# A change to a kernel

A Trainium2 kernel in raw Bass. Each change is traced through the code before it is run; then its result is given, and at the end why.

## The inputs

The reference program's inputs, by name, type and shape:

~~~text
x: float32 [4, 256, 256]
itok_BxS_13_99985: int32 [4, 256]
ctx_2048: float32 [4, 256, 256]
itok_BxS_0_1023: int32 [4, 256]
mask_BxSx4224_bf0: bool [4, 256, 528]
L0_ffn_gate_w: float32 [256, 768]
L0_ffn_up_w: float32 [256, 768]
L0_ffn_down_w: float32 [768, 256]
L0_ffn_gate_scale: float32 [768]
L0_ffn_up_scale: float32 [768]
L0_ffn_down_scale: float32 [256]
L1_ffn_w1: float32 [704, 256]
L1_ffn_w2: float32 [256, 704]
L1_ffn_w3: float32 [704, 256]
L2_xattn_wq: float32 [256, 256]
L2_xattn_wk: float32 [256, 256]
L2_xattn_wv: float32 [256, 256]
L2_xattn_wo: float32 [256, 256]
L2_ffn_gate_w: float32 [1024, 256]
L2_ffn_gate_b: float32 [1024]
L2_ffn_val_w: float32 [1024, 256]
L2_ffn_val_b: float32 [1024]
L2_ffn_out_w: float32 [256, 1024]
L2_ffn_out_b: float32 [256]
L3_xattn_W_kvc: float32 [256, 64]
L3_xattn_W_dq: float32 [256, 96]
L3_xattn_W_uq: float32 [96, 2048]
L3_xattn_W_qr: float32 [96, 1024]
L3_xattn_W_uk: float32 [64, 2048]
L3_xattn_W_kr: float32 [64, 64]
L3_xattn_W_uv: float32 [64, 2048]
L3_xattn_W_o: float32 [2048, 256]
L3_ffn_gate_w: float32 [256, 64]
L3_ffn_gate_proj_w: float32 [64, 256, 96]
L3_ffn_up_proj_w: float32 [64, 256, 96]
L3_ffn_down_proj_w: float32 [64, 96, 256]
~~~

## The kernel

This version passes the check below. Parts that the changes do not touch are left out, as marked.

~~~python
from contextlib import ExitStack
import numpy as np
import concourse.bass as bass
from concourse import mybir
F32 = mybir.dt.float32
F32R = mybir.dt.float32r
BF16 = mybir.dt.bfloat16
F16 = mybir.dt.float16
FP8 = mybir.dt.float8e4
I32 = mybir.dt.int32
U32 = mybir.dt.uint32
ALU = mybir.AluOpType
ACT = mybir.ActivationFunctionType
AX = mybir.AxisListType
P = 128
NT = 8
D = 256
EPS = 1e-5
MAGIC = 12582912.0
HALF = 1536.0
MAGIC_HALF = MAGIC + 0x6600
FAR = -float(2.0 ** 100)
E7 = 64
CAP = 192
FIRST, LAST = 4, 62
LOWS = 5
ROW = 288
# ... lines 28 to 33 stand in the diff
WN = (("w1", 1408, 704 * 256), ("w3", 1408, 704 * 256), ("w2", 1536, 704 * 256), ("g2", 2048, 1 << 18),
      ("v2", 2048, 1 << 18), ("o2", 2048, 1 << 18))
def expert(n):
    shift = FIRST + E7 - LAST
    return n if n < FIRST else n + shift - FIRST if n < LAST else n - LAST + FIRST
class Count:
    def __init__(self, sem, base):
        self.sem, self.base = sem, base
    def at(self, n):
        return self.sem, self.base + n
class Signals:
    def __init__(self, nc, ctx):
        self.nc, self.ctx = nc, ctx
        self.sems, self.value = {}, {}
# ... lines 48 to 56 left out
class Room:
    def __init__(self, nc, at):
        self.nc, self.at = nc, at
# ... lines 60 to 72 left out
def memory(nc, ctx, m):
    m.B = [ctx.enter_context(nc.psum_tensor(f"bank{i}", [P, 512], F32)) for i in range(8)]
# ... lines 75 to 78 left out
    m.X = a("X", [P, NT, D])
    hn = a.at
    m.HN = a("HN", [P, NT, D])
    m.ident, m.ones, m.before = [a(n, [P, P]) for n in ("ident", "ones", "before")]
# ... lines 83 to 85 left out
    m.mv = a("mv", [P, NT, 2])
    m.ve, m.rs, m.sh, m.idf, m.segf = [a(n, [P, NT]) for n in ("ve", "rs", "sh", "idf", "segf")]
    m.zt = a("zt", [P, ROW])
    m.place = a("place", [P, NT])
# ... lines 90 to 96 stand in the diff
    m.rsum = a("rsum", [P, 12])
# ... lines 98 to 102 left out
    rest = a.at
    a = Room(nc, rest)
# ... lines 105 to 110 stand in the diff
    m.CN = a("CN", [P, NT, D])
    m.CT = a("CT", [P, 4, 2, D])
    after_context = a.at
    m.w0 = a("w0", [P, 3, 1536], F32R)
# ... lines 115 to 118 left out
    m.w0raw = a("w0raw", [P, 3, 1536])
    m.w0q = a("w0q", [P, 3, 1536], FP8)
    m.sl = [a(f"sl{i}", [P, 512]) for i in range(2)]
    m.u0 = [a(f"u0{i}", [P, 2, 512]) for i in range(2)]
    m.u0h, m.u0l = [[a(f"u0{n}{i}", [P, 2, 512], F32R) for i in range(2)] for n in "hl"]
# ... lines 124 to 128 left out
    m.hh, m.hl = [a("h" + n, [P, 4, 512], F32R) for n in "hl"]
# ... lines 130 to 177 left out
    a.at = al.at
# ... lines 179 to 182 left out
    m.iota = a("iota", [P, 256])
# ... lines 184 to 187 left out
    top = a.at
# ... lines 189 to 237 left out
    m.top7, m.fit7 = a("top7", [1, 1]), a("fit7", [1, 1], I32)
# ... lines 239 to 261 left out
    assert a.at <= top + 5120
    a = Room(nc, rest)
    m.rw7 = [a(f"rw7{i}", [P, NT, 2, D]) for i in range(2)]
    assert a.at <= rest + 7 * 5120
# ... lines 266 to 271 stand in the diff
    f.mx, f.mc, f.rc, f.dg, f.du = [al(f"{tag}x{i}", [P, NT]) for i in range(5)]
    f.hmx, f.hmc, f.hrc, f.dh = [al(f"{tag}y{i}", [P, NT]) for i in range(4)]
    f.xf = [ax(f"{tag}xf{i}", [P, D]) for i in range(3)]
# ... lines 275 to 282 left out
def mm3(T, out, lh, ll, rh, rl, first, last, **kw):
    T.matmul(out, lh, rh, start=first, stop=False, **kw)
    T.matmul(out, lh, rl, start=False, stop=False, **kw)
    return T.matmul(out, ll, rh, start=False, stop=last, **kw)
def low_half(a, n):
    return a.bitcast(BF16).rearrange("p (n two) -> p n two", two=2)[:, 0:n, 0]
class Norm:
    def __init__(self, nc, m, sig, turned=True, rows=None, width=1.0, shifted=0):
# ... lines 291 to 296 stand in the diff
    def vector_stats(self, t, x):
        V, m = self.nc.vector, self.m
        V.wait_ge(*x)
        V.bn_stats(m.st[:, t, :], m.X[:, t, :]).then_inc(self.bn.sem, 1)
        V.wait_ge(*self.bn.at(t + 1))
        V.bn_aggr(m.mv[:, t, :], m.st[:, t, :]).then_inc(self.mv.sem, 1)
    def vector_var(self, g):
        V, m = self.nc.vector, self.m
        p = slice(2 * g, 2 * g + 2)
        V.wait_ge(*self.mv.at(2 * g + 2))
        V.tensor_scalar(m.ve[:, p], m.mv[:, p, 1], EPS, self.width, ALU.add, ALU.mult).then_inc(self.var.sem, 1)
    def gpsimd_rstd(self, g):
        G, m = self.nc.gpsimd, self.m
        p = slice(2 * g, 2 * g + 2)
        G.wait_ge(*self.var.at(g + 1))
        G.tensor_tensor(m.rs[:, p], m.ve[:, p], m.neghalf[:], ALU.pow).then_inc(self.rstd.sem, 1)
    def vector_apply(self, g):
        V, m = self.nc.vector, self.m
        V.wait_ge(*self.rstd.at(g + 1))
# ... lines 316 to 321 stand in the diff
            G.wait_ge(*self.rstd.at(g + 1))
            G.tensor_scalar(m.sh[:, t:t + 1], m.mv[:, t, 0:1], m.rs[:, t:t + 1], -1.0, ALU.mult,
                            ALU.mult).then_inc(self.shift.sem, 1)
        for t in (2 * g, 2 * g + 1):
            G.wait_ge(*self.shift.at(t + 1))
            G.tensor_scalar(self.rows[:, t, :], m.X[:, t, :], m.rs[:, t:t + 1], m.sh[:, t:t + 1], ALU.mult,
# ... lines 328 to 334 stand in the diff
            for j in range(2):
                i = T.transpose(m.B[g % 2][:, c * 256 + j * 128:c * 256 + j * 128 + 128],
                                m.HN[:, 2 * g + j, c * 128:c * 128 + 128], m.ident[:])
        i.then_inc(self.tr.sem, 1)
    def scalar_high(self, g):
        A, m = self.nc.scalar, self.m
        A.wait_ge(*self.tr.at(g + 1))
        A.copy(m.HTh[:, :, 256 * g:256 * g + 256],
               m.B[g % 2][:].rearrange("p (c n) -> p c n", c=2)).then_inc(self.hth.sem, 1)
    def vector_low(self, g):
        V, m = self.nc.vector, self.m
        w = slice(256 * g, 256 * g + 256)
        V.wait_ge(*self.hth.at(g + 1))
        V.tensor_tensor(m.HTl[:, :, w], m.B[g % 2][:].rearrange("p (c n) -> p c n", c=2),
                        m.HTh[:, :, w].bitcast(F32), ALU.subtract).then_inc(self.htl.sem, 1)
    def vector_rest(self, x):
        self.vector_stats(7, x(7))
        self.vector_var(3)
        self.vector_low(2)
        self.vector_apply(3)
    def gpsimd(self):
# ... lines 356 to 364 stand in the diff
    def sync():
# ... lines 366 to 373 stand in the diff
            S.dma_start(m.w0raw[:, k, :], io["w0"][:, k, :]).then_inc(m.ld_w0[k].sem, 16)
# ... lines 375 to 377 left out
        S.wait_ge(*m.const.at(6))
        for e in range(expert(FIRST), E7, 8):
            n = min(8, E7 - e)
            S.dma_start(m.buf_in[e * CAP:(e + n) * CAP, :].rearrange("(p r) n -> p r n", r=2 * n),
                        m.zt[0:96, :].unsqueeze(1).to_broadcast([96, 2 * n, ROW])).then_inc(m.zeroed.sem, 16)
    def gpsimd():
        G, c = nc.gpsimd, m.const
        G.memset(m.ident[:], 0.0).then_inc(c.sem, 1)
        G.wait_ge(*c.at(1))
        G.affine_select(out=m.ident[:], in_=m.ident[:], compare_op=ALU.not_equal, fill=1.0, base=0,
                        pattern=[[-1, P]], channel_multiplier=1).then_inc(c.sem, 1)
        G.memset(m.neghalf[:], -0.5).then_inc(c.sem, 1)
        G.memset(m.ones[:], 1.0).then_inc(c.sem, 1)
        G.memset(m.zt[:, 0:BASE], 0.0).then_inc(c.sem, 1)
        G.memset(m.zt[:, BASE:ROW], float(NONE)).then_inc(c.sem, 1)
        G.iota(m.placei[:], pattern=[[2, NT]], base=0, channel_multiplier=2 * NT).then_inc(c.sem, 1)
        G.wait_ge(*c.at(7))
# ... lines 395 to 404 stand in the diff
    done = m.xfinal = lambda t: x.at(16 * (t // 4) + 12 + t % 4 + 1)
    nxt = m.next_norm = Norm(nc, m, sig)
    up, gate, hid, hidh, hidl, down = [sig(n, 16) for n in ("up", "gate", "hid", "hid_hi", "hid_lo", "down")]
    em = sig("token_masks", 8)
    m.cth, m.ctl = sig("ctxT_hi", 4), sig("ctxT_lo", 4)
    w0q, m.w0r = sig("w0_fp8", 3), sig("w0", 3)
    def bank(k, f):
        return 2 + (2 * k + f) % 4
    def tensor_up(k):
        n, e = divmod(k, 4)
        if e == 0:
            T.wait_ge(*norm.htl.at(2 * n + 2))
# ... lines 417 to 455 left out
                nxt.tensor_turn(1)
# ... lines 457 to 462 stand in the diff
                norm.scalar_high(1)
        for k in range(8):
            for f in range(2):
                A.wait_ge(*up.at(2 * k + f + 1))
                A.activation(m.sl[f][:], B[bank(k, f)][:], ACT.Silu).then_inc(gate.sem, 1)
                A.wait_ge(*hid.at(2 * k + f + 1))
                A.copy(m.u0h[k % 2][:, f, :], m.u0[k % 2][:, f, :]).then_inc(hidh.sem, 1)
# ... lines 470 to 472 left out
            if k in (1, 3, 5):
                A.wait_ge(*w0q.at(k // 2 + 1))
# ... lines 475 to 478 left out
    def vector_masks():
# ... lines 480 to 489 left out
    def vector_add(k, banks=(0, 1)):
# ... lines 491 to 502 left out
    def vector_stats(t):
        norm.vector_stats(t, m.ld_x[t // 2].at(16))
        if t % 2:
            norm.vector_var(t // 2)
# ... lines 507 to 557 left out
    def gpsimd():
        norm.gpsimd()
        for k in range(8):
            for f in range(2):
                G.wait_ge(*hidh.at(2 * k + f + 1))
                G.tensor_tensor(m.u0l[k % 2][:, f, :], m.u0[k % 2][:, f, :], m.u0h[k % 2][:, f, :].bitcast(F32),
                                ALU.subtract).then_inc(hidl.sem, 1)
# ... lines 565 to 571 stand in the diff
    norm = m.next_norm
    x = m.x = sig("x", 8)
    m.xfinal = lambda t: x.at(t + 1)
    done = m.xfinal
    m.norm = norm
    nxt = m.next_norm = Norm(nc, m, sig, False, width=32.0)
    up, gate, hid, hidh, hidl = [sig(n, 12) for n in ("up", "gate", "hid", "hid_hi", "hid_lo")]
    part, down, scaled = sig("down_part", 10), sig("down", 8), sig("down_scaled", 8)
# ... lines 580 to 586 stand in the diff
    down_bank = (0, 1, 6, 7)
    m.l0f_scaled = scaled
    def sync_load(k):
        name, cols, _ = WN[k]
# ... lines 591 to 597 stand in the diff
        S.dma_start(m.xraw[:], io["w4"]).then_inc(m.w4ld.sem, 16)
    def tensor_up(k):
        n, i6 = divmod(k, 6)
        bg, bu = 2 + 2 * (k % 2), 3 + 2 * (k % 2)
        if i6 == 0:
            T.wait_ge(*norm.htl.at(2 * n + 2))
        if k == 0:
            T.wait_ge(*m.w0r.at(3))
        if k >= 2:
            T.wait_ge(*hid.at(k - 1))
        c6 = slice(i6 * 128, i6 * 128 + 128)
        w = slice(n * 512, n * 512 + 512)
        for bank, wt in ((bg, gwv), (bu, uwv)):
# ... lines 611 to 633 left out
    def tensor():
        for k in range(15):
            if 1 <= k < 12:
                tensor_up(k)
            if k in (1, 2):
                norm.tensor_turn(k + 1)
            if k >= 3:
                tensor_down(k - 3)
    def scalar():
        A.wait_ge(*m.ld_scale.at(48))
        A.wait_ge(*m.ld_ctx.at(16))
        for k in range(12):
            A.wait_ge(*up.at(k + 1))
            A.activation(m.sg0[k % 2][:], B[2 + 2 * (k % 2)][:], ACT.Silu,
                         scale=m.gs[:, k % 6:k % 6 + 1]).then_inc(gate.sem, 1)
# ... lines 649 to 708 left out
    m.gpsimd_add, m.l0f_up = gpsimd_add, tensor_up
    return {"tensor": tensor, "scalar": scalar, "vector": vector, "gpsimd": gpsimd, "sync": sync}
def l1x(nc, io, m, sig):
    T, V, A, G, S, B = nc.tensor, nc.vector, nc.scalar, nc.gpsimd, nc.sync, m.B
    norm, prev = m.next_norm, m.xfinal
    x = m.x = sig("x", NT)
    done = m.xfinal = lambda t: x.at(t + 1)
    nxt = m.next_norm = Norm(nc, m, sig, False)
# ... lines 717 to 739 left out
        S.dma_start(m.iota[:], io["iota"].partition_broadcast(P)).then_inc(m.tabld.sem, 16)
# ... lines 741 to 786 left out
        t, heads = pair(k)
# ... lines 788 to 805 left out
        t, heads = pair(k)
# ... lines 807 to 877 left out
        t, heads = pair(k)
# ... lines 879 to 959 left out
    T, V, A, G, S, B = nc.tensor, nc.vector, nc.scalar, nc.gpsimd, nc.sync, m.B
    nh, nk = hid // 2, (hid + 127) // 128
    norm, prev = m.next_norm, m.xfinal
    x = m.x_of[hid] = sig("x", NT)
    done = m.xfinal = lambda t: x.at(t + 1)
    nxt = m.next_norm = Norm(nc, m, sig, shifted=6)
# ... lines 966 to 972 left out
    up, gate, hd = [sig(n, 2 * NT) for n in ("up", "gate", "hid_p" if bias else "hid")]
# ... lines 974 to 1017 left out
        pb, hl = B[6][:].bitcast(BF16), low_half(f.h[t % 3][:], hid)
# ... lines 1019 to 1048 left out
    def scalar_gate(t):
        if t % 2 == 0:
            A.wait_ge(*dg.at(t // 2 + 1))
        for c2 in range(2):
            A.wait_ge(*up.at(2 * t + c2 + 1))
            A.activation(f.sg[c2][:], B[2 + 2 * c2][:, 0:nh], ACT.Silu, scale=f.dg[:, t:t + 1]).then_inc(gate.sem, 1)
# ... lines 1055 to 1121 left out
    def vector_add(t):
        V.wait_ge(*dm.at(t + 1))
        V.wait_ge(*dh.at(t + 1))
        if bias:
            V.wait_ge(*xb.at(t + 1))
        V.scalar_tensor_tensor(m.X[:, t, :], B[7][:, 0:D], f.dh[:, t:t + 1], m.X[:, t, :], ALU.mult,
                               ALU.add).then_inc(x.sem, 1)
# ... lines 1129 to 1193 left out
    parts = {"tensor": tensor, "scalar": scalar, "vector": vector, "gpsimd": gpsimd}
# ... lines 1195 to 1198 left out
    T, V, A, G, S, B = nc.tensor, nc.vector, nc.scalar, nc.gpsimd, nc.sync, m.B
    norm, prev = m.next_norm, m.xfinal
    x = m.x = sig("x", NT)
    done = m.xfinal = lambda t: x.at(t + 1)
    nxt = m.next_norm = Norm(nc, m, sig, False)
# ... lines 1204 to 1406 left out
    A, G = nc.scalar, nc.gpsimd
    hi, m.axl_done = sig("w6_hi", 4), sig("w6_lo", 4)
    def scalar(k):
        if 3 <= k < 7:
            A.wait_ge(*m.w4ld.at(16))
            A.copy(m.axh[:, k - 3], m.xraw[:, k - 3]).then_inc(hi.sem, 1)
    def gpsimd(k):
        if 3 <= k < 7:
            G.wait_ge(*hi.at(k - 2))
            G.tensor_tensor(m.axl[:, k - 3], m.xraw[:, k - 3], m.axh[:, k - 3].bitcast(F32),
                            ALU.subtract).then_inc(m.axl_done.sem, 1)
        if k == 8:
            m.gpsimd_bias()
    return {"scalar": scalar, "gpsimd": gpsimd}
class Segments:
    def __init__(self, nc, m, sig):
        self.nc, self.m = nc, m
        self.seg = sig("segment", 4)
        self.turned, m.segments_checked = self.seg.at(2), self.seg.at(4)
    def vector(self):
        V, m, seg = self.nc.vector, self.m, self.seg
# ... lines 1428 to 1435 left out
    T, V, A, G, S, B = nc.tensor, nc.vector, nc.scalar, nc.gpsimd, nc.sync, m.B
# ... lines 1437 to 1440 left out
    rope, turned, added = sig("rope_keys", 2), sig("rope_turned", 2), sig("rope_added", 1)
    rows, m.rows_done = sig("value_rows", 1), sig("value_rows_sbuf", 1)
# ... lines 1443 to 1529 left out
    T, V, A, G, S, B = nc.tensor, nc.vector, nc.scalar, nc.gpsimd, nc.sync, m.B
# ... lines 1531 to 1534 left out
    rope, turned, added, roph = [sig(n, c) for n, c in (
        ("rope_keys", 4), ("rope_turned", 4), ("rope_added", 2), ("rope_hi", 4))]
    m.keys_done = sig("keys", 4)
    unit, rows, m.rows_done = sig("ident_fp32r", 1), sig("value_rows", 1), sig("value_rows_sbuf", 1)
# ... lines 1539 to 1657 left out
    T, V, A, G, B = nc.tensor, nc.vector, nc.scalar, nc.gpsimd, m.B
    norm, prev = m.next_norm, m.xfinal
    m.norm = norm
# ... lines 1661 to 1750 left out
    def gpsimd():
        norm.gpsimd_rstd(3)
        G.wait_ge(*norm.hn.at(8))
        gpsimd_rope_low()
    return {"tensor": tensor, "scalar": scalar, "vector": vector, "gpsimd": gpsimd}
def l3p_wide(nc, io, m, sig):
    T, V, A, G, B = nc.tensor, nc.vector, nc.scalar, nc.gpsimd, m.B
    norm, prev = m.next_norm, m.xfinal
    m.norm = norm
# ... lines 1760 to 1859 left out
    def gpsimd():
        norm.gpsimd_rstd(3)
        G.wait_ge(*norm.hn.at(8))
        gpsimd_rope_low()
    return {"tensor": tensor, "scalar": scalar, "vector": vector, "gpsimd": gpsimd}
def l3x(nc, io, m, sig):
    T, V, A, G, B = nc.tensor, nc.vector, nc.scalar, nc.gpsimd, m.B
    prev_norm = m.norm
    x = m.x = sig("x", NT)
    done = m.xfinal = lambda t: x.at(t + 1)
    m.next_norm = Norm(nc, m, sig, rows=m.row7[:, :, 0:D])
    r, w7 = m.router, m.weights = Router(nc, io, m, sig), Weights(nc, io, m, sig)
    done = m.xfinal
    bank = B[5]
# ... lines 1874 to 1887 left out
        S = nc.sync
# ... lines 1889 to 1927 left out
    def tensor_turn(k):
        T.wait_ge(*pn.at(k + 1))
        if k >= 1:
            T.wait_ge(*pt.at(k))
        for i in range(4):
            r = T.transpose(B[4][:, i * 128:i * 128 + 128], m.p6n[k % 5][:, i, :], m.ident[:])
        r.then_inc(tr.sem, 1)
# ... lines 1935 to 2089 left out
    T, V, A, G, B = nc.tensor, nc.vector, nc.scalar, nc.gpsimd, m.B
    prev_norm = m.norm
    x = m.x = sig("x", NT)
    done = m.xfinal = lambda t: x.at(t + 1)
    m.next_norm = Norm(nc, m, sig, rows=m.row7[:, :, 0:D])
    r, w7 = m.router, m.weights = Router(nc, io, m, sig), Weights(nc, io, m, sig)
    done = m.xfinal
    bank = B[0]
# ... lines 2098 to 2111 left out
        S = nc.sync
# ... lines 2113 to 2350 left out
class Weights:
    def __init__(self, nc, io, m, sig):
        self.nc, self.io, self.m = nc, io, m
        self.ld = [sig(f"load{s}", 16 * (E7 // 8)) for s in range(8)]
        self.hi = sig("w7_hi", E7)
        self.lo_v, self.lo_g = sig("w7_lo_v", E7 - FIRST), sig("w7_lo_g", FIRST)
# ... lines 2357 to 2367 left out
        S, m = self.nc.sync, self.m
# ... lines 2369 to 2371 left out
    def scalar_high(self, e):
        A, m = self.nc.scalar, self.m
        A.wait_ge(*self.ld[e % 8].at(16 * (e // 8 + 1)))
        A.copy(self.high(e)[:], self.whole(e)).then_inc(self.hi.sem, 1)
    def vector_low(self, e):
        V = self.nc.vector
        V.wait_ge(*self.hi.at(e + 1))
        V.tensor_tensor(self.low(e)[:], self.whole(e), self.high(e)[:].bitcast(F32),
                        ALU.subtract).then_inc(self.lo_v.sem, 1)
    def gpsimd_low(self, e):
        G = self.nc.gpsimd
        G.wait_ge(*self.hi.at(e + 1))
        G.tensor_tensor(self.low(e)[:], self.whole(e), self.high(e)[:].bitcast(F32),
                        ALU.subtract).then_inc(self.lo_g.sem, 1)
class Router:
    def __init__(self, nc, io, m, sig):
        self.nc, self.io, self.m = nc, io, m
        self.norm = m.next_norm
# ... lines 2390 to 2393 left out
        self.cnt, self.sl, self.s8, self.si = [sig(n, c) for n, c in (
            ("counts", 4), ("slots", 4), ("slots8", 8), ("slot_ids", 28))]
        self.total, self.top, m.fit = sig("counts", 1), sig("largest", 1), sig("fit", 1)
# ... lines 2397 to 2399 left out
        self.places = sig("places", 5)
    def sync(self):
        S, m = self.nc.sync, self.m
        S.dma_start(m.rg[:], self.io["rg"]).then_inc(self.rld.sem, 16)
        S.dma_start(m.base7[:], self.io["base"]).then_inc(self.bld.sem, 16)
    def gpsimd_small(self):
        G, m = self.nc.gpsimd, self.m
        G.tensor_copy(m.oneb[:], m.ones[:]).then_inc(self.small.sem, 1)
        G.tensor_copy(m.beforeb[:], m.before[:]).then_inc(self.small.sem, 1)
    def gpsimd_places(self):
        G, m, c = self.nc.gpsimd, self.m, self.places
        G.tensor_copy(m.row7[:, :, BASE:ROW], m.place[:].unsqueeze(2).to_broadcast([P, NT, ROW - BASE])).then_inc(
            c.sem, 1)
        G.iota(m.my7i[:], pattern=[[2 * CAP, (LAST - FIRST) // 2], [P, 3]], base=expert(FIRST) * CAP + 1,
               channel_multiplier=1).then_inc(c.sem, 1)
# ... lines 2415 to 2418 left out
    def vector_stats(self, g, x):
        for t in (2 * g, 2 * g + 1):
            self.norm.vector_stats(t, x(t))
        self.norm.vector_var(g)
    def tensor_turn(self, g, bank):
        T, m = self.nc.tensor, self.m
# ... lines 2425 to 2431 left out
        A, m = self.nc.scalar, self.m
# ... lines 2433 to 2435 left out
    def scalar_high(self, g):
        A, m = self.nc.scalar, self.m
        w = slice(256 * g, 256 * g + 256)
        A.wait_ge(*self.ht32.at(g + 1))
        A.copy(m.HTh[:, :, w], m.hT32[:, :, w]).then_inc(self.norm.hth.sem, 1)
    def vector_low(self, g):
        V, m = self.nc.vector, self.m
        w = slice(256 * g, 256 * g + 256)
        V.wait_ge(*self.norm.hth.at(g + 1))
        V.tensor_tensor(m.HTl[:, :, w], m.hT32[:, :, w], m.HTh[:, :, w].bitcast(F32), ALU.subtract).then_inc(
            self.norm.htl.sem, 1)
    def tensor_logits(self, g, bank):
        T, m = self.nc.tensor, self.m
# ... lines 2449 to 2458 left out
        V, m, p = self.nc.vector, self.m, slice(2 * g, 2 * g + 2)
# ... lines 2460 to 2472 left out
        T, m = self.nc.tensor, self.m
# ... lines 2474 to 2484 left out
    def tensor_total(self, bank):
        T, m = self.nc.tensor, self.m
        T.wait_ge(*self.sl.at(4))
        for t in range(NT):
# ... lines 2489 to 2495 stand in the diff
        V.wait_ge(*self.cnt.at(g + 1))
        V.tensor_tensor(m.sl7[:, p, :].rearrange("p m n -> p (m n)"), bank[:, 0:128],
                        m.mk7[:, 128 * g:128 * g + 128], ALU.mult).then_inc(self.sl.sem, 1)
        V.wait_ge(*self.sl.at(g + 1))
# ... lines 2500 to 2504 left out
        V, m, c = self.nc.vector, self.m, self.si
# ... lines 2506 to 2519 left out
        G, m = self.nc.gpsimd, self.m
# ... lines 2521 to 2530 left out
        G.indirect_dma_start(out=m.buf_in, out_offset=bass.IndirectOffsetOnAxis(ap=m.si7[:, t, j:j + 1], axis=0),
                             in_=m.row7[:, t, :], in_offset=None).then_inc(m.scattered.sem, 16)
# ... lines 2533 to 2536 left out
        A, m = self.nc.scalar, self.m
# ... lines 2538 to 2541 left out
        V, m = self.nc.vector, self.m
# ... lines 2543 to 2552 left out
        V, m = self.nc.vector, self.m
# ... lines 2554 to 2569 left out
        for t in (2 * g, 2 * g + 1):
            V.tensor_scalar(m.wt7[:, t, :], m.wt7[:, t, :], m.r7[:, t:t + 1], None, ALU.mult).then_inc(self.wt.sem, 1)
# ... lines 2572 to 2578 stand in the diff
    def __init__(self, nc, m, sig, runs, others=0):
        self.nc, self.m = nc, m
        self.up, self.gate, self.hid, self.hidh, self.hidl = [sig(n, runs + others) for n in (
            "up", "gate", "hid", "hid_hi", "hid_lo")]
        self.down = sig("down", 2 * runs + others)
# ... lines 2584 to 2599 left out
    def scalar(self, i, at):
        self.scalar_gate(i, at)
        self.scalar_high(i, at)
    def scalar_gate(self, i, at):
        A, m, n = self.nc.scalar, self.m, i % 2
        A.wait_ge(*self.up.at(at + 1))
        A.activation(m.sg7[n][:], m.B[self.up_banks(i)[0]][0:96, :], ACT.Silu).then_inc(self.gate.sem, 1)
    def scalar_high(self, i, at):
        A, m, n = self.nc.scalar, self.m, i % 2
        A.wait_ge(*self.hid.at(at + 1))
        A.copy(m.h7h[n][:], m.h7[n][:]).then_inc(self.hidh.sem, 1)
    def vector(self, i, at):
        self.vector_hidden(i, at)
        self.vector_low(i, at)
    def vector_hidden(self, i, at):
        V, m, n = self.nc.vector, self.m, i % 2
        V.wait_ge(*self.gate.at(at + 1))
        V.tensor_tensor(m.h7[n][:], m.B[self.up_banks(i)[1]][0:96, :], m.sg7[n][:], ALU.mult).then_inc(self.hid.sem, 1)
    def vector_low(self, i, at):
        V, m, n = self.nc.vector, self.m, i % 2
        V.wait_ge(*self.hidh.at(at + 1))
        V.tensor_tensor(m.h7l[n][:], m.h7[n][:], m.h7h[n][:].bitcast(F32), ALU.subtract).then_inc(self.hidl.sem, 1)
# ... lines 2622 to 2633 left out
    def vector_add(self, i, e, n, downs, x, before):
# ... lines 2635 to 2643 left out
def head(nc, io, m, sig):
# ... lines 2645 to 2653 left out
    def down(i):
# ... lines 2655 to 2727 left out
    def gpsimd():
        r.norm.gpsimd_rstd(3)
        for step in range(m.scatter_steps, 13):
            r.gpsimd_scatters(2, step)
        for i in range(16):
            r.gpsimd_scatter(3, i)
    return {"tensor": tensor, "scalar": scalar, "vector": vector, "gpsimd": gpsimd, "sync": sync}
def few(nc, io, m, sig):
# ... lines 2736 to 2741 left out
    up, gate, hid, hidh, hidl, down = dense.up, dense.gate, dense.hid, dense.hidh, dense.hidl, dense.down
# ... lines 2743 to 2757 left out
    def rows(buf, e):
# ... lines 2759 to 2864 left out
    def scalar_gate(s):
        n, w = part(s)
        A.wait_ge(*up.at(s + 1))
        A.activation(m.sg7[s % 3][:, 0:CAP], B[2 + s % 2][0:96, 0:CAP], ACT.Silu).then_inc(gate.sem, 1)
# ... lines 2869 to 2907 left out
    def vector_low(s):
        n, w = part(s)
        V.wait_ge(*hidh.at(s + 1))
        V.tensor_tensor(m.h7l[n][:, w], m.h7[n][:, w], m.h7h[n][:, w].bitcast(F32), ALU.subtract).then_inc(hidl.sem, 1)
# ... lines 2912 to 3039 left out
    def scalar():
        for k in range(runs):
            dense.scalar(k, k)
            if k % 2 and FIRST + 8 + k // 2 < E7:
                w7.scalar_high(FIRST + 8 + k // 2)
# ... lines 3045 to 3061 left out
def program(nc, io, ctx):
# ... lines 3063 to 3069 stand in the diff
    value = reached(dict(sig.value))
    with nc.If(fit == 1):
        for part in few(nc, io, m, sig).values():
            part()
    sig.value = {name: value.get(name, 0) for name in sig.sems}
    with nc.Else():
# ... lines 3076 to 3082 stand in the diff
    loads = FIRST + NW
# ... lines 3084 to 3088 left out
def again(nc, m, sig):
# ... lines 3090 to 3099 left out
    def leave(engine):
        def wait():
            engine.drain().then_inc(left.sem, 1)
            engine.wait_ge(*left.at(5))
# ... lines 3104 to 3112 stand in the diff
             prepare_stage(nc, io, m, sig), attend_stage(nc, io, m, sig), head(nc, io, m, sig)]
    for engine in ("sync", "gpsimd", "tensor", "scalar", "vector"):
        for part in parts:
            if engine in part:
# ... lines 3117 to 3128 left out
def layouts(i):
    a = {k: np.asarray(v) for k, v in i.items()}
    def rows(m, n=None):
# ... lines 3132 to 3166 left out
    up = a["L3_ffn_up_proj_w"].reshape(64, 2, P, 96).transpose(0, 2, 1, 3).reshape(64, P, 192)
    dn = np.concatenate([a["L3_ffn_down_proj_w"], np.zeros((64, 32, D), np.float32)], 1)
    z["w7"] = np.concatenate([gp, up, dn], 2)
    z["base"] = np.tile(np.arange(E7, dtype=np.float32) * CAP + 1, 2)[None]
# ... lines 3171 to 3186 left out
~~~

## The check

Each version is built for the chip and then run in the instruction-level simulator with its race detector on. The run must end, and the outputs must be finite and agree with the reference within bounds. A version can fail by a data race, a semaphore race, a deadlock, NaN or inf, wrong values, a read of memory that it has not written, or a refusal by the build. The simulator fills memory that was never written with NaN and refuses most reads of bytes that still belong to an earlier tile.

## Change 1, to the kernel above

~~~diff
--- before.py
+++ after.py
@@ -28,6 +28,7 @@
 S8, W8, BASE = D, D + 8, D + 16
 NONE = 8 * 1024
 NEAR, BAD = 128, 1024.0
+FEW = 128
 RSC = float(1.0 / np.sqrt(np.float32(32)))
 SC4 = 1.0 / 16.0
 SC6 = float(np.float32(1.0) / np.sqrt(np.float32(192)))
@@ -90,7 +91,7 @@
     m.placei = a("placei", [P, NT], I32)
     m.ids, m.seg = a("ids", [P, NT], I32), a("seg", [P, NT], I32)
     m.ge, m.em = a("ge", [P, 3, NT]), a("em", [P, 4, NT])
-    m.bad = m.ge[:, 0:2, :]
+    m.bad = a("bad", [P, 3, NT])
     m.HTh, m.HTl = [a("HT" + n, [P, 2, 1024], F32R) for n in "hl"]
     after_turned = a.at
     m.CTh, m.CTl = [a("CT" + n, [P, 4, 2, D], F32R) for n in "hl"]
@@ -105,6 +106,7 @@
     m.CNh, m.CNl = [a("CN" + n, [P, NT, D], F32R) for n in "hl"]
     m.ax_at = (a.at, a.at + 8192)
     m.axh, m.axl = [a("x2" + n, [P, 4, 2 * D], F32R) for n in "hl"]
+    compact_memory(nc, m, rest, a.at)
     second = a.at
     m.xraw = a("xraw", [P, 4, 2 * D])
     context = a.at
@@ -266,6 +268,19 @@
     a = Room(nc, rest + NW * 5120 + 12 * 2048)
     m.rw7.append(Room(nc, a.at + NX * 3 * ROW * 4)("rw72", [P, NT, 2, D]))
     m.rw7.append(a("rw73", [P, NT, 2, D]))
+def compact_memory(nc, m, at, end):
+    a = Room(nc, at)
+    m.pick, m.pickT = a("pick", [P, NT, FEW]), a("pickT", [FEW, NT, P])
+    m.seq, m.seqi = a("seq", [P, FEW]), a("seqi", [P, FEW], I32)
+    m.own, m.owni = a("own", [P, 1]), a("owni", [P, 1], I32)
+    m.rank24, m.rank, m.nth = a("rank24", [P, 3, NT]), a("rank", [P, NT]), a("nth", [P, NT])
+    m.tot24 = a("tot24", [3 * NT, 1])
+    m.under, m.emc = a("under", [P, 3]), a("emc", [P, 2])
+    m.xch, m.xcl = [a("xc" + n, [P, 2, FEW], F32R) for n in "hl"]
+    m.slc, m.uc = a("slc", [P, 3, 2, FEW]), a("uc", [P, 3, 2, FEW])
+    m.uch, m.ucl = [a("uc" + n, [P, 3, 2, FEW], F32R) for n in "hl"]
+    m.yc = [a(f"yc{i}", [FEW, D]) for i in range(3)]
+    assert a.at <= end
 def ffn_memory(a, ax, ag, al, tag, hid, bias):
     f = Mem()
     nh, nk = hid // 2, (hid + 127) // 128
@@ -291,6 +306,7 @@
         self.nc, self.m, self.width = nc, m, width
         self.rows = m.HN if rows is None else rows
         self.bn, self.mv, self.hn = sig("bn", NT), sig("meanvar", NT), sig("normed", NT)
+        self.late = None
         self.var, self.rstd, self.shift = sig("var", 4), sig("rstd", 4), sig("shift", shifted)
         if turned:
             self.tr, self.hth, self.htl = sig("normed_T", 4), sig("normed_T_hi", 4), sig("normed_T_lo", 4)
@@ -316,6 +332,20 @@
         for t in (2 * g, 2 * g + 1):
             V.tensor_scalar(self.rows[:, t, :], m.X[:, t, :], m.mv[:, t, 0:1], m.rs[:, t:t + 1],
                             ALU.subtract, ALU.mult).then_inc(self.hn.sem, 1)
+    def applied(self, g):
+        return self.late.at(2 * g - 2) if self.late and g >= 2 else self.hn.at(2 * g + 2)
+    def gpsimd_shift(self, g):
+        G, m = self.nc.gpsimd, self.m
+        for t in (2 * g, 2 * g + 1):
+            G.wait_ge(*self.rstd.at(g + 1))
+            G.tensor_scalar(m.sh[:, t:t + 1], m.mv[:, t, 0:1], m.rs[:, t:t + 1], -1.0, ALU.mult,
+                            ALU.mult).then_inc(self.shift.sem, 1)
+    def scalar_apply(self, g):
+        A, m = self.nc.scalar, self.m
+        A.wait_ge(*self.shift.at(2 * g - 2))
+        for t in (2 * g, 2 * g + 1):
+            A.activation(self.rows[:, t, :], m.X[:, t, :], ACT.Identity, scale=m.rs[:, t:t + 1],
+                         bias=m.sh[:, t:t + 1]).then_inc(self.late.sem, 1)
     def gpsimd_apply(self, g):
         G, m = self.nc.gpsimd, self.m
         for t in (2 * g, 2 * g + 1):
@@ -328,7 +358,7 @@
                             ALU.add).then_inc(self.hn.sem, 1)
     def tensor_turn(self, g):
         T, m = self.nc.tensor, self.m
-        T.wait_ge(*self.hn.at(2 * g + 2))
+        T.wait_ge(*self.applied(g))
         if g >= 2:
             T.wait_ge(*self.htl.at(g - 1))
         for c in range(2):
@@ -356,9 +386,10 @@
         for g in range(4):
             self.gpsimd_rstd(g)
 def begin(nc, io, m, sig):
-    m.const = sig("consts", 10)
+    m.const = sig("consts", 14)
     m.ld_x = [sig(f"load{g}", 16) for g in range(4)]
     m.ld_ctxT, m.ld_ids, m.ld_ctx, m.ld_seg = [sig(f"load{i}", 16) for i in range(4, 8)]
+    m.ld_ctxT3 = sig("ld_rows4", 16)
     m.ld_w0 = [sig(f"load{k}", 16) for k in range(8, 11)]
     m.ld_scale = sig("load11", 48)
     m.zeroed = sig("slots_zeroed", 16 * 8)
@@ -366,8 +397,11 @@
         S = nc.sync
         for g in range(4):
             S.dma_start(m.X[:, 2 * g:2 * g + 2, :], io["x"][:, 2 * g:2 * g + 2, :]).then_inc(m.ld_x[g].sem, 16)
-        S.dma_start(m.CT[:], io["ctxT"]).then_inc(m.ld_ctxT.sem, 16)
-        S.dma_start(m.ids[:], io["ids"]).then_inc(m.ld_ids.sem, 16)
+            if g == 0:
+                S.dma_start(m.ids[:], io["ids"]).then_inc(m.ld_ids.sem, 16)
+            if g == 1:
+                S.dma_start(m.CT[:, 3], io["ctxT"][:, 3]).then_inc(m.ld_ctxT3.sem, 16)
+        S.dma_start(m.CT[:, 0:3], io["ctxT"][:, 0:3]).then_inc(m.ld_ctxT.sem, 16)
         S.dma_start(m.CN[:], io["ctx"]).then_inc(m.ld_ctx.sem, 16)
         S.dma_start(m.seg[:], io["seg"]).then_inc(m.ld_seg.sem, 16)
         for k in range(3):
@@ -395,10 +429,341 @@
         G.tensor_copy(m.place[:], m.placei[:]).then_inc(c.sem, 1)
         G.affine_select(out=m.before[:], in_=m.ones[:], compare_op=ALU.is_ge, fill=0.0, base=-1,
                         pattern=[[1, P]], channel_multiplier=-1).then_inc(c.sem, 1)
+        G.iota(m.seqi[:], pattern=[[1, FEW]], base=0, channel_multiplier=0).then_inc(c.sem, 1)
+        G.iota(m.owni[:], pattern=[[1, 1]], base=0, channel_multiplier=1).then_inc(c.sem, 1)
+        G.wait_ge(*c.at(11))
+        G.tensor_copy(m.seq[:], m.seqi[:]).then_inc(c.sem, 1)
+        G.tensor_copy(m.own[:], m.owni[:]).then_inc(c.sem, 1)
         G.tensor_copy(m.identb[:], m.ident[:]).then_inc(c.sem, 1)
-        G.wait_ge(*c.at(10))
+        G.wait_ge(*c.at(14))
     return {"sync": sync, "gpsimd": gpsimd}
 def l0x(nc, io, m, sig):
+    T, V, A, G, B = nc.tensor, nc.vector, nc.scalar, nc.gpsimd, m.B
+    norm = m.norm = Norm(nc, m, sig, shifted=4)
+    norm.late = sig("normed_hi", 4)
+    x = m.x = sig("x", 16)
+    done = m.xfinal = lambda t: x.at(4 + 4 * (t // 4) + t + 1)
+    nxt = m.next_norm = Norm(nc, m, sig)
+    up, gate, hid, hidh, hidl, down = [sig(n, c) for n, c in (
+        ("up", 4), ("gate", 4), ("hid", 4), ("hid_hi", 4), ("hid_lo", 4), ("down", 4))]
+    ge, em, few = sig("segment", 4), sig("token_masks", 4), sig("places", 7)
+    totals, ranks, pick = sig("counts", 1), sig("slots", 1), sig("chosen", NT)
+    turned, turnedc = sig("value_rows", 2), sig("value_rows_sbuf", 2)
+    rows, rowh, rowl = sig("normed_T_f32", 1), sig("latents_hi", 1), sig("latents_lo", 1)
+    upc, gatec, hidc, hidch, hidcl, downc = [sig(n, 2) for n in (
+        "scores", "exps", "masked", "heads_hi", "heads_lo", "heads")]
+    own, spread = sig("heads_out", 3), sig("down_part", 4)
+    m.cth, m.ctl = sig("ctxT_hi", 4), sig("ctxT_lo", 4)
+    w0q, m.w0r = sig("w0_fp8", 3), sig("w0", 3)
+    order = (3, 0, 1, 2)
+    def em24():
+        return m.em[:, 0:3, :].rearrange("p e t -> p (e t)")
+    def tensor_ranks():
+        T.wait_ge(*em.at(4))
+        T.matmul(B[7][0:3 * NT, 0:1], em24(), m.ones[:, 0:1], start=True, stop=True).then_inc(totals.sem, 1)
+        T.wait_ge(*few.at(1))
+        T.matmul(B[7][:, 32:32 + 3 * NT], m.before[:], em24(), start=True, stop=False)
+        T.matmul(B[7][:, 32:32 + 3 * NT], m.tot24[:].to_broadcast([3 * NT, P]), m.before[0:3 * NT, 0:3 * NT],
+                 start=False, stop=True)
+        T.matmul(B[7][:, 64:64 + 3 * NT], m.tot24[:].to_broadcast([3 * NT, P]), m.before[0:3 * NT, 1:1 + 3 * NT],
+                 start=True, stop=True).then_inc(ranks.sem, 1)
+    def tensor_rows():
+        for c in range(2):
+            for t in range(NT):
+                if c == 0:
+                    T.wait_ge(*pick.at(t + 1))
+                i = T.matmul(B[6][:, c * FEW:c * FEW + FEW], m.HN[:, t, c * 128:c * 128 + 128], m.pick[:, t, :],
+                             start=(t == 0), stop=(t == NT - 1))
+        i.then_inc(rows.sem, 1)
+    def tensor_pick_turn(h):
+        if h:
+            T.wait_ge(*turnedc.at(1))
+        else:
+            T.wait_ge(*few.at(7))
+        for i in range(4):
+            r = T.transpose(B[7][:, i * 128:i * 128 + 128], m.pick[:, 4 * h + i, :], m.ident[:])
+        r.then_inc(turned.sem, 1)
+    def tensor_up(n):
+        T.wait_ge(*norm.htl.at(2 * n + 2))
+        T.wait_ge(*m.ctl.at(1))
+        for f in range(2):
+            for c in range(2):
+                i = mm3(T, B[2 + 2 * n + f][:], m.CTh[:, 3, c, f * 128:f * 128 + 128],
+                        m.CTl[:, 3, c, f * 128:f * 128 + 128], m.HTh[:, c, n * 512:n * 512 + 512],
+                        m.HTl[:, c, n * 512:n * 512 + 512], c == 0, c == 1)
+            i.then_inc(up.sem, 1)
+    def few_bank(e):
+        return B[2 + e // 2][:, e % 2 * 256:e % 2 * 256 + 256].rearrange("p (f n) -> p f n", f=2)
+    def tensor_up_few(part):
+        if part == 0:
+            T.wait_ge(*rowl.at(1))
+            T.wait_ge(*hid.at(2))
+        for e in ((0, 1), (2,))[part]:
+            T.wait_ge(*m.ctl.at(e + 2))
+            for f in range(2):
+                for c in range(2):
+                    i = mm3(T, few_bank(e)[:, f, :], m.CTh[:, e, c, f * 128:f * 128 + 128],
+                            m.CTl[:, e, c, f * 128:f * 128 + 128], m.xch[:, c, :], m.xcl[:, c, :], c == 0, c == 1)
+        i.then_inc(upc.sem, 1)
+    def few_out(e):
+        return B[7][:, e * 256:e * 256 + 256] if e < 2 else B[6][:, 0:256]
+    def tensor_down_few(part):
+        T.wait_ge(*hidcl.at(part + 1))
+        if part == 0:
+            T.wait_ge(*turnedc.at(2))
+        for e in ((0, 1), (2,))[part]:
+            for f in range(2):
+                i = mm3(T, few_out(e), m.uch[:, e, f, :], m.ucl[:, e, f, :], m.CTh[:, e, f, :], m.CTl[:, e, f, :],
+                        f == 0, f == 1)
+        i.then_inc(downc.sem, 1)
+    def tensor_down(n):
+        T.wait_ge(*hidl.at(2 * n + 2))
+        if n == 0:
+            T.wait_ge(*norm.htl.at(4))
+        for j in range(2):
+            b = 4 * n + j
+            for i2 in range(2):
+                q = (2 * j + i2) * 128
+                for f in range(2):
+                    i = mm3(T, B[b][:, i2 * 256:i2 * 256 + 256], m.u0h[n][:, f, q:q + 128], m.u0l[n][:, f, q:q + 128],
+                            m.CTh[:, 3, f, :], m.CTl[:, 3, f, :], f == 0, f == 1)
+            i.then_inc(down.sem, 1)
+    def spread_bank(t):
+        return B[(2, 3, 6, 7)[t // 2]][:, t % 2 * 256:t % 2 * 256 + 256]
+    def tensor_spread(n):
+        if n == 0:
+            T.wait_ge(*own.at(3))
+        for t in range(4 * n, 4 * n + 4):
+            i = T.matmul(spread_bank(t), m.pickT[:, t, :], m.yc[2][:], start=True, stop=True)
+            if t % 2:
+                i.then_inc(spread.sem, 1)
+    def tensor():
+        T.wait_ge(*m.const.at(14))
+        tensor_ranks()
+        norm.tensor_turn(0)
+        norm.tensor_turn(1)
+        norm.tensor_turn(2)
+        norm.tensor_turn(3)
+        tensor_rows()
+        tensor_up(0)
+        tensor_pick_turn(0)
+        tensor_up_few(0)
+        tensor_up_few(1)
+        tensor_pick_turn(1)
+        tensor_up(1)
+        tensor_down_few(0)
+        tensor_down_few(1)
+        tensor_down(0)
+        tensor_spread(0)
+        tensor_down(1)
+        tensor_spread(1)
+        nxt.tensor_turn(0)
+        nxt.tensor_turn(1)
+        m.l0f_up(0)
+        T.wait_ge(*x.at(12))
+    def scalar_context(k):
+        if k == 0:
+            A.wait_ge(*m.ld_ctxT3.at(16))
+        if k == 1:
+            A.wait_ge(*m.ld_ctxT.at(16))
+        A.copy(m.CTh[:, order[k]], m.CT[:, order[k]]).then_inc(m.cth.sem, 1)
+    def scalar_gate(n):
+        for f in range(2):
+            A.wait_ge(*up.at(2 * n + f + 1))
+            if n:
+                A.wait_ge(*hid.at(f + 1))
+            A.activation(m.sl[f][:], B[2 + 2 * n + f][:], ACT.Silu).then_inc(gate.sem, 1)
+    def scalar_high(n):
+        for f in range(2):
+            A.wait_ge(*hid.at(2 * n + f + 1))
+            A.copy(m.u0h[n][:, f, :], m.u0[n][:, f, :]).then_inc(hidh.sem, 1)
+    def part_of(part):
+        return (slice(0, 2), slice(2, 3))[part]
+    def few_banks(part):
+        return B[2 + part][:, 0:(512, 256)[part]].rearrange("p (e f n) -> p e f n", f=2, n=FEW)
+    def scalar_gate_few(part):
+        A.wait_ge(*upc.at(part + 1))
+        A.activation(m.slc[:, part_of(part)], few_banks(part), ACT.Silu).then_inc(gatec.sem, 1)
+    def scalar_high_few(part):
+        A.wait_ge(*hidc.at(part + 1))
+        A.copy(m.uch[:, part_of(part)], m.uc[:, part_of(part)]).then_inc(hidch.sem, 1)
+    def scalar_pick(h):
+        A.wait_ge(*turned.at(h + 1))
+        A.copy(m.pickT[:, 4 * h:4 * h + 4, :], B[7][:].rearrange("p (t n) -> p t n", t=4)).then_inc(turnedc.sem, 1)
+    def scalar_w0(k):
+        A.wait_ge(*w0q.at(k + 1))
+        A.copy(m.w0[:, k, :], m.w0q[:, k, :]).then_inc(m.w0r.sem, 1)
+    def scalar():
+        scalar_context(0)
+        norm.scalar_high(0)
+        norm.scalar_high(1)
+        norm.scalar_apply(2)
+        norm.scalar_apply(3)
+        norm.scalar_high(2)
+        norm.scalar_high(3)
+        for k in range(1, 4):
+            scalar_context(k)
+        A.wait_ge(*rows.at(1))
+        A.copy(m.xch[:], B[6][:, 0:2 * FEW].rearrange("p (c n) -> p c n", c=2)).then_inc(rowh.sem, 1)
+        scalar_gate(0)
+        scalar_pick(0)
+        scalar_high(0)
+        scalar_gate_few(0)
+        scalar_gate_few(1)
+        scalar_high_few(0)
+        scalar_high_few(1)
+        scalar_pick(1)
+        scalar_gate(1)
+        scalar_high(1)
+        for k in range(3):
+            scalar_w0(k)
+        nxt.scalar_high(0)
+        nxt.scalar_high(1)
+    def vector_masks():
+        V.wait_ge(*m.ld_ids.at(16))
+        V.tensor_copy(m.idf[:], m.ids[:]).then_inc(ge.sem, 1)
+        V.wait_ge(*ge.at(1))
+        for k in range(3):
+            V.tensor_scalar(m.ge[:, k, :], m.idf[:], 3125.0 * (k + 1), None, ALU.is_ge).then_inc(ge.sem, 1)
+        V.wait_ge(*ge.at(4))
+        V.tensor_scalar(m.em[:, 0, :], m.ge[:, 0, :], -1.0, 1.0, ALU.mult, ALU.add).then_inc(em.sem, 1)
+        V.tensor_tensor(m.em[:, 1, :], m.ge[:, 0, :], m.ge[:, 1, :], ALU.subtract).then_inc(em.sem, 1)
+        V.tensor_tensor(m.em[:, 2, :], m.ge[:, 1, :], m.ge[:, 2, :], ALU.subtract).then_inc(em.sem, 1)
+        V.tensor_copy(m.em[:, 3, :], m.ge[:, 2, :]).then_inc(em.sem, 1)
+    def vector_totals():
+        V.wait_ge(*totals.at(1))
+        V.tensor_copy(m.tot24[:], B[7][0:3 * NT, 0:1]).then_inc(few.sem, 1)
+    def vector_ranks():
+        V.wait_ge(*ranks.at(1))
+        V.tensor_tensor(m.rank24[:].rearrange("p e t -> p (e t)"), B[7][:, 32:32 + 3 * NT], em24(),
+                        ALU.mult).then_inc(few.sem, 1)
+        V.wait_ge(*few.at(2))
+        V.reduce_sum(m.rank[:], m.rank24[:].rearrange("p e t -> p t e"), AX.X).then_inc(few.sem, 1)
+        V.wait_ge(*few.at(3))
+        V.scalar_tensor_tensor(m.nth[:], m.em[:, 3, :], 2.0 * FEW, m.rank[:], ALU.mult, ALU.add).then_inc(few.sem, 1)
+    def vector_owners():
+        ends = B[7][:, 64:64 + 3 * NT].rearrange("p (e t) -> p e t", t=NT)[:, :, NT - 1]
+        V.tensor_scalar(m.under[:], ends, m.own[:, 0:1], None, ALU.is_gt).then_inc(few.sem, 1)
+        V.tensor_scalar(m.bad[:, 2, :], B[7][:, 63 + 3 * NT:64 + 3 * NT].to_broadcast([P, NT]), float(FEW), BAD, ALU.is_gt,
+                        ALU.mult).then_inc(few.sem, 1)
+        V.wait_ge(*few.at(5))
+        V.tensor_tensor(m.emc[:], m.under[:, 1:3], m.under[:, 0:2], ALU.subtract).then_inc(few.sem, 1)
+    def vector_stats(t):
+        norm.vector_stats(t, m.ld_x[t // 2].at(16))
+        if t % 2:
+            norm.vector_var(t // 2)
+    def vector_hidden(n):
+        for f in range(2):
+            V.wait_ge(*gate.at(2 * n + f + 1))
+            V.tensor_tensor(m.u0[n][:, f, :], B[2 + 2 * n + f][:], m.sl[f][:], ALU.mult).then_inc(hid.sem, 1)
+    def vector_hidden_few(part):
+        V.wait_ge(*gatec.at(part + 1))
+        V.tensor_tensor(m.uc[:, part_of(part)], few_banks(part), m.slc[:, part_of(part)], ALU.mult).then_inc(hidc.sem, 1)
+    def vector_low_few(part):
+        V.wait_ge(*hidch.at(part + 1))
+        V.tensor_tensor(m.ucl[:, part_of(part)], m.uc[:, part_of(part)], m.uch[:, part_of(part)].bitcast(F32),
+                        ALU.subtract).then_inc(hidcl.sem, 1)
+    def vector_w0(k):
+        V.wait_ge(*m.ld_w0[k].at(16))
+        V.tensor_copy(m.w0q[:, k, :], m.w0raw[:, k, :], saturate=False).then_inc(w0q.sem, 1)
+    def vector_out_few():
+        V.wait_ge(*downc.at(1))
+        V.tensor_scalar(m.yc[0][:], few_out(0), m.under[:, 0:1], None, ALU.mult).then_inc(own.sem, 1)
+        V.wait_ge(*own.at(1))
+        V.scalar_tensor_tensor(m.yc[1][:], few_out(1), m.emc[:, 0:1], m.yc[0][:], ALU.mult, ALU.add).then_inc(own.sem, 1)
+        V.wait_ge(*own.at(2))
+        V.wait_ge(*downc.at(2))
+        V.scalar_tensor_tensor(m.yc[2][:], few_out(2), m.emc[:, 1:2], m.yc[1][:], ALU.mult, ALU.add).then_inc(own.sem, 1)
+    def vector_add(n):
+        for j in range(2):
+            V.wait_ge(*down.at(2 * n + j + 1))
+            for i2 in range(2):
+                t = 4 * n + 2 * j + i2
+                V.scalar_tensor_tensor(m.X[:, t, :], B[4 * n + j][:, i2 * 256:i2 * 256 + 256], m.em[:, 3, t:t + 1],
+                                       m.X[:, t, :], ALU.mult, ALU.add).then_inc(x.sem, 1)
+    def vector_add_few(g):
+        V.wait_ge(*spread.at(g + 1))
+        for t in (2 * g, 2 * g + 1):
+            V.wait_ge(*x.at(t + 1 + 4 * (t // 4)))
+            V.tensor_tensor(m.X[:, t, :], spread_bank(t), m.X[:, t, :], ALU.add).then_inc(x.sem, 1)
+    def vector_next(g):
+        for t in (2 * g, 2 * g + 1):
+            nxt.vector_stats(t, done(t))
+        nxt.vector_var(g)
+    def vector():
+        vector_stats(0)
+        vector_masks()
+        vector_stats(1)
+        vector_totals()
+        vector_stats(2)
+        vector_stats(3)
+        norm.vector_apply(0)
+        vector_ranks()
+        vector_stats(4)
+        vector_stats(5)
+        norm.vector_apply(1)
+        norm.vector_low(0)
+        vector_stats(6)
+        vector_stats(7)
+        norm.vector_low(1)
+        vector_owners()
+        norm.vector_low(2)
+        norm.vector_low(3)
+        V.wait_ge(*rowh.at(1))
+        V.tensor_tensor(m.xcl[:], B[6][:, 0:2 * FEW].rearrange("p (c n) -> p c n", c=2), m.xch[:].bitcast(F32),
+                        ALU.subtract).then_inc(rowl.sem, 1)
+        vector_hidden(0)
+        vector_w0(0)
+        vector_hidden_few(0)
+        vector_hidden_few(1)
+        vector_low_few(0)
+        vector_low_few(1)
+        vector_hidden(1)
+        vector_w0(1)
+        vector_w0(2)
+        vector_out_few()
+        vector_add(0)
+        vector_add_few(0)
+        vector_next(0)
+        vector_add_few(1)
+        vector_next(1)
+        nxt.vector_apply(0)
+        nxt.vector_apply(1)
+        vector_add(1)
+        nxt.vector_low(0)
+        nxt.vector_low(1)
+        for g in range(2, 4):
+            vector_add_few(g)
+            vector_next(g)
+    def gpsimd_context(k):
+        e = order[k]
+        G.wait_ge(*m.cth.at(k + 1))
+        G.tensor_tensor(m.CTl[:, e], m.CT[:, e], m.CTh[:, e].bitcast(F32), ALU.subtract).then_inc(m.ctl.sem, 1)
+    def gpsimd_low(n):
+        for f in range(2):
+            G.wait_ge(*hidh.at(2 * n + f + 1))
+            G.tensor_tensor(m.u0l[n][:, f, :], m.u0[n][:, f, :], m.u0h[n][:, f, :].bitcast(F32),
+                            ALU.subtract).then_inc(hidl.sem, 1)
+    def gpsimd():
+        norm.gpsimd_rstd(0)
+        gpsimd_context(0)
+        norm.gpsimd_rstd(1)
+        norm.gpsimd_rstd(2)
+        norm.gpsimd_shift(2)
+        norm.gpsimd_rstd(3)
+        norm.gpsimd_shift(3)
+        G.wait_ge(*few.at(4))
+        for t in range(NT):
+            G.tensor_scalar(m.pick[:, t, :], m.seq[:], m.nth[:, t:t + 1], None, ALU.is_equal).then_inc(pick.sem, 1)
+        for k in range(1, 4):
+            gpsimd_context(k)
+        gpsimd_low(0)
+        gpsimd_low(1)
+        nxt.gpsimd_rstd(0)
+        nxt.gpsimd_rstd(1)
+    m.l0x_over = x.at(16)
+    return {"tensor": tensor, "scalar": scalar, "vector": vector, "gpsimd": gpsimd}
+def l0x_wide(nc, io, m, sig):
     T, V, A, G, B = nc.tensor, nc.vector, nc.scalar, nc.gpsimd, m.B
     norm = m.norm = Norm(nc, m, sig)
     x = m.x = sig("x", 32)
@@ -457,6 +822,7 @@
     def scalar():
         norm.scalar_high(0)
         A.wait_ge(*m.ld_ctxT.at(16))
+        A.wait_ge(*m.ld_ctxT3.at(16))
         for e in range(4):
             A.copy(m.CTh[:, e], m.CT[:, e]).then_inc(m.cth.sem, 1)
             if e == 0:
@@ -565,7 +931,7 @@
             if k == 5:
                 nxt.gpsimd_rstd(0)
                 nxt.gpsimd_rstd(1)
-    m.l0x_hidl = hidl
+    m.l0x_over = hidl.at(16)
     return {"tensor": tensor, "scalar": scalar, "vector": vector, "gpsimd": gpsimd}
 def l0f(nc, io, m, sig):
     T, V, A, G, S, B = nc.tensor, nc.vector, nc.scalar, nc.gpsimd, nc.sync, m.B
@@ -580,7 +946,7 @@
     m.cnh, m.cnl = sig("ctx_hi", NT), sig("ctx_lo", NT)
     m.rawld = [sig(f"load{i}", 32) for i in range(3)]
     m.w4ld = sig("load4", 16)
-    hidl_before = m.l0x_hidl
+    before = m.l0x_over
     gwv = m.w0[:, 0, :].rearrange("p (c m) -> p c m", c=2)
     uwv = m.w0[:, 1, :].rearrange("p (c m) -> p c m", c=2)
     dwv = m.w0[:, 2, :].rearrange("p (c m) -> p c m", c=6)
@@ -591,7 +957,7 @@
         S.dma_start(m.raw[k % 3][:, 0:cols], io[name]).then_inc(m.rawld[k % 3].sem, 16)
     m.sync_load = sync_load
     def sync():
-        S.wait_ge(*hidl_before.at(16))
+        S.wait_ge(*before)
         S.wait_ge(*m.w0r.at(3))
         for k in range(3):
             sync_load(k)
@@ -2489,7 +2855,7 @@
             T.matmul(bank[0:1, 0:64], m.oneb[:, 0:1], m.mk7[:, t * 64:t * 64 + 64], start=(t == 0),
                      stop=(t == NT - 1))
         T.wait_ge(*m.segments_checked)
-        T.matmul(bank[0:1, 64:64 + 2 * NT], m.ones[:, 0:1], m.bad.rearrange("p a t -> p (a t)"), start=True,
+        T.matmul(bank[0:1, 64:64 + 3 * NT], m.ones[:, 0:1], m.bad.rearrange("p a t -> p (a t)"), start=True,
                  stop=True).then_inc(self.total.sem, 1)
     def vector_slots(self, g, bank):
         V, m, p = self.nc.vector, self.m, slice(2 * g, 2 * g + 2)
@@ -2572,7 +2938,7 @@
     def vector_fit(self, bank):
         V, m = self.nc.vector, self.m
         V.wait_ge(*self.total.at(1))
-        V.reduce_max(m.top7[:], bank[0:1, 0:64 + 2 * NT], AX.X).then_inc(self.top.sem, 1)
+        V.reduce_max(m.top7[:], bank[0:1, 0:64 + 3 * NT], AX.X).then_inc(self.top.sem, 1)
         V.wait_ge(*self.top.at(1))
         V.tensor_scalar(m.fit7[:], m.top7[:], float(CAP), None, ALU.is_le).then_inc(m.fit.sem, 1)
 class Dense:
@@ -3063,7 +3429,7 @@
     m, sig = Mem(), Signals(nc, ctx)
     memory(nc, ctx, m)
     m.slots_used = True
-    stages(nc, io, m, sig, keys, l3p, l3x)
+    stages(nc, io, m, sig, l0x, keys, l3p, l3x)
     for engine in (nc.scalar, nc.gpsimd, nc.tensor, nc.sync, nc.vector):
         engine.wait_ge(*m.fit.at(1))
     fit = nc.values_load(m.fit7[0:1, 0:1], min_val=0, max_val=1)
@@ -3076,7 +3442,7 @@
         for part in again(nc, m, sig).values():
             part()
         m.slots_used = False
-        stages(nc, io, m, sig, keys_wide, l3p_wide, l3x_wide)
+        stages(nc, io, m, sig, l0x_wide, keys_wide, l3p_wide, l3x_wide)
         for part in every(nc, io, m, sig).values():
             part()
 def reached(value):
@@ -3104,9 +3470,9 @@
         return wait
     return {"sync": sync, "gpsimd": leave(nc.gpsimd), "tensor": leave(nc.tensor), "scalar": leave(nc.scalar),
             "vector": leave(nc.vector)}
-def stages(nc, io, m, sig, key_stage, prepare_stage, attend_stage):
+def stages(nc, io, m, sig, expert_stage, key_stage, prepare_stage, attend_stage):
     m.x_of, m.ahead = {}, {}
-    parts = [begin(nc, io, m, sig), l0x(nc, io, m, sig), l0f(nc, io, m, sig), l1x(nc, io, m, sig),
+    parts = [begin(nc, io, m, sig), expert_stage(nc, io, m, sig), l0f(nc, io, m, sig), l1x(nc, io, m, sig),
              bitffn(nc, io, m, sig, m.f1, 704, ("w1", "w3", "w2"), (0, 1, 2), 7, False, l2w(nc, io, m, sig)),
              l2x(nc, io, m, sig),
              bitffn(nc, io, m, sig, m.f2, 1024, ("g2", "v2", "o2"), (3, 4, 5), 6, True, key_stage(nc, io, m, sig)),
~~~

### Trace

1. Diff in order.
- `FEW = 128`; `m.bad` becomes its own `[P, 3, NT]` tile.
- `compact_memory` lays pick, rank, compact hidden and output tiles over `rest..a.at`.
- `Norm` gains `late`, `applied`, `gpsimd_shift`, `scalar_apply`; `tensor_turn` waits `applied(g)`.
- `begin`: consts 10 to 14, the CT load split in two, ids moved earlier, four new GpSimd writes.
- New `l0x`, using banks 0 to 7 and many signals; the old one becomes `l0x_wide`.
- `l0x_over` replaces `l0x_hidl`; the total and maximum take 3*NT columns; `stages` takes an expert stage.

2. Space of `compact_memory`, per partition: pick 4096 + pickT 4096 + seq and seqi 1024 + small tiles about 320 + xch/xcl 2048 + slc and uc 6144 + uch/ucl 6144 + yc 3072, about 26.9 KB. The region holds CNh, CNl, axh and axl at 8192 each, 32768. `assert a.at <= end` holds.

3. Constants. The memsets, select and iotas give 7 up to `G.wait_ge(*c.at(7))`; place 8, before 9, seqi 10, owni 11, then `G.wait_ge(*c.at(11))`, seq 12, own 13, identb 14. `sig("consts", 14)` agrees. `m.own` is read by VectorE in `vector_owners`, which follows `ranks`, which TensorE raises after `T.wait_ge(*m.const.at(14))`. Closed.

4. CT load. `m.CT[:, 3]` has ld_ctxT3 and `m.CT[:, 0:3]` has ld_ctxT. `scalar_context(0)` takes order[0] = 3 after ld_ctxT3, k=1 takes 0 after ld_ctxT. Each load has a semaphore of its own. GpSimd reads CT after `cth`. Ordered.

5. PSUM bank 7 in `tensor_ranks`. Do the start flags clear an open group? The Trainium skill's PSUM page says a first matmul clears the bits of the whole bank on its quadrants. Column 0 is finished and copied out (`few.at(1)`) before columns 32:56 start; that group's second matmul follows its first directly, and only then does 64:88 start. No open partial sum is lost. The next writer, `tensor_pick_turn(0)`, waits `few.at(7)`: tot24 1, rank24 2, rank 3, nth 4, under 5, bad 6, emc 7. All readers of the bank are done.

6. `before` is 1 where column > partition; slice `1:25` makes it inclusive, so 64:88 holds inclusive totals and index 87 (`63+24`) is the grand total. The ranks and limits have the right meaning; the third plane of `bad` has its writer in `m.bad[:, 2, :]`. The first two planes are presumably written by Segments, whose lines are left out.

7. The other banks. `few_bank` uses 2 and 3 after `hid.at(2)`, so the Silu and multiply reads of up(0) are over. `tensor_up(1)` uses 4 and 5. `few_out(2)` reuses bank 6 after `hidcl`, which follows `rowl`. `spread` uses 2, 3, 6, 7 after `own.at(3)`. No conflict appears.

8. Signal counts. `Count(sem, base)` answers `at(n)` with `base + n`, semaphores are shared by name (`sig.sems`, `sig.value`), and the same names are declared again in each stage. So the second declaration of a name starts above the first by its declared count. The body of `Signals` is left out, but `base` and `value` have no other use in print. Declared against made in `l0x`: up 4 = 2x2; hid 4; down 4; x 16 = 8 + 8; few 7; chosen 8; own 3; spread 4; shift 4 = `gpsimd_shift(2)`, `(3)`; normed_hi 4 = `scalar_apply(2)`, `(3)`. These agree.

9. Does `normed` agree too? The constructor still has `sig("normed", NT)`, eight per Norm. In the old stage four `vector_apply` calls would make eight. In the new `l0x`, VectorE calls `norm.vector_apply(0)` and `norm.vector_apply(1)`, two increments of `hn` each: 4. Tiles 4 to 7 go through `scalar_apply`, which ends `.then_inc(self.late.sem, 1)`. Nothing printed adds the other 4 to `hn`. For this Norm the turns are met: applied(0) = hn 2, applied(1) = hn 4, applied(2) = late 2, applied(3) = late 4. So the first Norm does not stall.

10. The next Norm. `nxt = m.next_norm = Norm(nc, m, sig)` is declared after it, so its `hn` base is 8. `nxt.late` is None, so `nxt.tensor_turn(0)` waits `hn.at(2)` = 10, and `nxt.tensor_turn(1)` waits 12. The semaphore stands at 4. `nxt.vector_apply(0)` brings 6, `nxt.vector_apply(1)` brings 8.

11. Can anything else bring 10 in time? VectorE then does `vector_add(1)`, whose `down.at(3)` and `down.at(4)` come from `tensor_down(1)`, issued before the turn, so it proceeds. Next is `nxt.vector_low(0)`, which waits `hth.at(1)` of nxt. That is raised by `nxt.scalar_high(0)`, which waits `tr.at(1)`, raised by `nxt.tensor_turn(0)`, which waits for 10. VectorE cannot reach any later `vector_apply` of this Norm, as its program is in order. GpSimd's printed work in `l0x` ends with `nxt.gpsimd_rstd(1)`; `gpsimd_apply` would need `shift` slots, and nxt has `shifted=0`. The circle TensorE to ScalarE to VectorE is closed: normed stays at 8 against 10.

12. Remaining places. `sync` of `l0f` waits `x.at(16)`, reached only by `vector_add_few(3)` after the stuck instruction, so loads stop as well. The `l0x_wide` lines and the ctx-high writes of `l0f` over the `compact_memory` region are partly left out, and are not reached before the stall.

13. Weighing. The mismatch is independent of timing: every schedule of the first pass stops at `nxt.tensor_turn(0)`. Earlier accesses traced in banks 2 to 7 and the new tiles were ordered. The remaining doubt is the unseen body of `Signals`. The forecast is a hang in the first expert stage, with TensorE waiting for `normed` at 10.

Verdict before the run: it deadlocks (chance of passing: 7 in 100).

### Result

The version deadlocked.

~~~text
DeadlockException: Deadlock detected!
simulate(): machine quiescent with 31 timeline(s) still parked — deadlock:
  core 0 I-1606: parked on SemWait { wait: SyncWait { sync_type: semaphore, id: 117, ant_name: Some("normed"), wait_mode: sem_ge_imm, wait_value: Some(10), wait_reg: None }, receive_overhead_ns: 29 }
  core 0 I-495: parked on SemWait { wait: SyncWait { sync_type: semaphore, id: 125, ant_name: Some("x"), wait_mode: sem_ge_imm, wait_value: Some(16), wait_reg: None }, receive_overhead_ns: 0 }
  core 0 I-5044: parked on SemWait { wait: SyncWait { sync_type: semaphore, id: 121, ant_name: Some("normed_T"), wait_mode: sem_ge_imm, wait_value: Some(5), wait_reg: None }, receive_overhead_ns: 8 }
[cut]
~~~

## Trying a fix

Steps 9 to 11 found this: instruction I-1606 is parked on `normed` at 10, base 8 plus 2, with I-495 on `x` at 16 and I-5044 on `normed_T` at 5 behind it. The four applications that `scalar_apply` signals on `late` must be counted on `hn`, so that all eight declared increments are made.

~~~diff
--- before.py
+++ after.py
@@ -334,5 +334,5 @@
                             ALU.subtract, ALU.mult).then_inc(self.hn.sem, 1)
     def applied(self, g):
-        return self.late.at(2 * g - 2) if self.late and g >= 2 else self.hn.at(2 * g + 2)
+        return self.hn.at(2 * g + 2)
     def gpsimd_shift(self, g):
         G, m = self.nc.gpsimd, self.m
@@ -346,5 +346,5 @@
         for t in (2 * g, 2 * g + 1):
             A.activation(self.rows[:, t, :], m.X[:, t, :], ACT.Identity, scale=m.rs[:, t:t + 1],
-                         bias=m.sh[:, t:t + 1]).then_inc(self.late.sem, 1)
+                         bias=m.sh[:, t:t + 1]).then_inc(self.hn.sem, 1)
     def gpsimd_apply(self, g):
         G, m = self.nc.gpsimd, self.m
@@ -441,5 +441,4 @@
     T, V, A, G, B = nc.tensor, nc.vector, nc.scalar, nc.gpsimd, m.B
     norm = m.norm = Norm(nc, m, sig, shifted=4)
-    norm.late = sig("normed_hi", 4)
     x = m.x = sig("x", 16)
     done = m.xfinal = lambda t: x.at(4 + 4 * (t // 4) + t + 1)
~~~

The first Norm now makes 4 + 4 increments, so `nxt.tensor_turn(0)` finds 10 after `nxt.vector_apply(0)`. Two engines raising one semaphore could race, but `scalar_apply(2)` follows `scalar_high(1)`, whose wait on `tr.at(2)` follows the turn that waited for `hn.at(4)`; the ScalarE increments therefore come after all four of VectorE's. The other printed counts agree. A second fault in left-out lines of `l0f` or `again` remains the risk, but a pass is likelier. Chance of passing: 77 in 100.

The patched version passed the check.

The pass confirms that `normed` now reaches the waits at 10 and 12 and that no race is reported; the patched version was not run on a chip. The patch cures the fault and gives up only the separate `late` semaphore, leaving `self.late = None` unused. The cause's "must be counted on `hn`" is too strong: declaring four for this Norm would also move the next base.

## Why change 1 failed

A name's next base advances by the count declared for it, not by the increments made, so the two must agree wherever the name is declared again and waited on, unless the carried count is corrected first, as `reached` does before the `Else` branch. The rule follows from the parked wait together with the code; the body of `Signals` is left out. Before the change the stage likely made all eight increments on `hn` itself, in lines partly left out.

A chip (not run) would hang too: by the code, no increment that could bring 10 precedes the wait.

The trace in hindsight. The forecast was right, and steps 9 to 11 decided it. The message confirms the wait and, likely, step 12's stopped loads.

Step 8 inferred the base rule with the body of `Signals` unseen; `wait_value: Some(10)` settles it. Step 6 guessed that Segments writes the first two planes of `bad`, and step 12 left the `l0f` writes over the compact region open; the deadlock settles neither, though the patched version passes the check with both unchanged. Step 8's remark that `value` has no other use in print is wrong: `program` prints `value = reached(dict(sig.value))` and assigns `sig.value` again before the `Else` branch. Those lines carry counts over to the other branch and do not touch the bases within the first pass, so the forecast stands.

To carry over. When a change moves some of a signal's increments to another semaphore, recount the increments still made against the count declared for that name, and follow the next declaration's base to its first wait.
